# A change to a kernel

A Trainium2 kernel in raw Bass. Each change is traced through the code before it is run; then its result is given, and at the end why.

## The inputs

From the reference program:

~~~python
kernel_name = 'mk_seq_preln_d1_jaxref_r4_ec02d0'
~~~

The reference program's inputs, by name, type and shape:

~~~text
L0_attn_x: float32 [8, 1024, 256]
L0_attn_w_qkv: float32 [768, 256]
L0_attn_w_out: float32 [256, 256]
L0_attn_b_out: float32 [256]
L0_ffn_norm1_w: float32 [256]
L0_ffn_norm2_w: float32 [256]
L0_ffn_Wq: float32 [256, 256]
L0_ffn_Wdkv: float32 [128, 256]
L0_ffn_Wuk: float32 [256, 128]
L0_ffn_Wuv: float32 [256, 128]
L0_ffn_Wo: float32 [256, 256]
L0_ffn_ln_g: float32 [128]
L0_ffn_ln_b: float32 [128]
L0_ffn_gate_w: float32 [4, 256]
L0_ffn_gate_b: float32 [4]
L0_ffn_W1: float32 [4, 1024, 256]
L0_ffn_b1: float32 [4, 1024]
L0_ffn_W2: float32 [4, 256, 1024]
L0_ffn_b2: float32 [4, 256]
~~~

## The kernel

This version passes the check below. Parts that the changes do not touch are left out, as marked.

~~~python
from contextlib import ExitStack
import concourse.bass as bass
from concourse import mybir
P = 128
D = 256
HEADS, HD = 16, 16
LAT = 128
EXPERTS, HID = 4, 1024
B, T = 8, 1024
TT = T // P
DC = D // P
HC = HID // P
HALF = 512
GROUP = 4
GROUPS = HEADS // GROUP
VC = P // GROUP
PARTS = 3
TERMS = [(0, 0), (1, 0), (2, 0), (0, 1), (1, 1), (0, 2)]
STACK = len(TERMS) * HD
SCALE = 1.0 / 4.0
MASKED = -1e30
SLOTS = 3
F32 = mybir.dt.float32
BF16 = mybir.dt.bfloat16
ALU = mybir.AluOpType
ACT = mybir.ActivationFunctionType
AX_X = mybir.AxisListType.X
STEPS = []
# ... lines 29 to 32 left out
NSTEP = len(STEPS)
NALL = GROUPS * NSTEP
# ... lines 35 to 41 left out
        half = STEPS[i][0]
# ... lines 43 to 58 left out
def closes(s):
    i = s % NSTEP
    return i == NSTEP - 1 or STEPS[i + 1][0] != STEPS[i][0]
UNITS = [("q", 0), ("k", 0), ("q", 1), ("k", 1)]
NU = len(UNITS)
SCHED = [attention_schedule(0), attention_schedule(1)]
def plan_slots():
    uses = [("xt", 0, c) for c in range(DC)]
    uses += [("proj", 0, 0), ("proj", 0, 1)]
    for u in range(NU):
        uses.append(("swap", 0, u))
        if u + 2 < NU:
            uses.append(("proj", 0, u + 2))
    uses += [("v", 0, h) for h in range(2)]
    uses += [x for x in SCHED[0] if x[0] in ("num", "den")]
    uses += [("yt", 0, c) for c in range(DC)] + [("op", 0, h) for h in range(2)]
    uses += [("xt", 1, c) for c in range(DC)]
    uses += [("lat",), ("proj", 1, 0), ("proj", 1, 2), ("lt",), ("swap", 1, 0), ("swap", 1, 2)]
    uses += [("proj", 1, 1), ("proj", 1, 3), ("swap", 1, 1), ("swap", 1, 3)]
    uses += [("v", 1, h) for h in range(2)]
    uses += [x for x in SCHED[1] if x[0] in ("num", "max")]
    uses += [("yt", 1, c) for c in range(DC)] + [("op", 1, h) for h in range(2)]
    uses += [("xt", 2, c) for c in range(DC)]
    uses += [("gate",), ("oht",)] + [("b2", h) for h in range(2)]
    for e in range(EXPERTS):
        uses += [("h", e, h, n) for h in range(2) for n in range(HC // 2)]
        uses += [("y", e, h) for h in range(2)]
    return {key: n for n, key in enumerate(uses)}
ORDER = [[0, 1, 2, 3], [0, 2, 1, 3]]
SLOT = plan_slots()
BANK = {x: n for n, x in enumerate(x for a in range(2) for x in SCHED[a] if x[0] in ("ot", "mx"))}
HALVES = {x: n for n, x in enumerate(("pv", a, s) for a in range(2) for s in range(NALL) if closes(s))}
def jobs_before(a, n, rotated):
    return 2 * n + rotated if a == 0 else 2 * NU + n
def build(nc, x, wqkv, wout, bout, norms, wq, wdkv, wuk, wuv, wo, lnp, gate, gate_b, w1, b1, w2, b2,
          cos, sin, perm, ident_f, ident_b, mask_b, out):
    scratch = nc.dram_tensor("head_parts", (6, HEADS, PARTS, HD, T), BF16, kind="Internal").ap()
    max_scratch = nc.dram_tensor("max_parts", (2, PARTS, GROUP, T), BF16, kind="Internal").ap()
    with ExitStack() as ctx:
        def sb(name, shape, dt=F32):
            return ctx.enter_context(nc.sbuf_tensor(name, shape, dt))
        def sem(name):
            return ctx.enter_context(nc.semaphore(name))
        slots = [ctx.enter_context(nc.psum_tensor(f"slot{i}", [P, 2 * HALF], F32)) for i in range(SLOTS)]
        o_bank = ctx.enter_context(nc.psum_tensor("o_bank", [P, HALF], F32))
        t_bank = ctx.enter_context(nc.psum_tensor("t_bank", [P, HALF], F32))
# ... lines 105 to 113 left out
        gate_b_sb = sb("gate_b_sb", [P, EXPERTS])
        norms_sb = sb("norms_sb", [P, 2, DC])
        ln_sb = sb("ln_sb", [P, 2])
        b1_sb = sb("b1_sb", [P, EXPERTS, HC])
        b2_sb = sb("b2_sb", [EXPERTS, D])
        cos_sb = sb("cos_sb", [P, 2, T])
        sin_sb = sb("sin_sb", [P, 2, T])
        perm_sb = sb("perm_sb", [P, 2, P])
        idf = sb("idf", [P, P])
        idb = sb("idb", [P, P], BF16)
        mask_sb = sb("mask_sb", [P, 2, P], BF16)
        xs = sb("xs", [P, TT, D])
        xn = sb("xn", [P, TT, D])
        zs = sb("zs", [P, TT, D])
        xt = sb("xt", [P, DC, T])
        tmp = sb("tmp", [P, 4 * T])
# ... lines 130 to 135 left out
        plain = sb("plain", [P, 2, 2, GROUP * T], BF16)
        turned = sb("turned", [P, 2, 2, GROUP * T], BF16)
        prob = sb("prob", [P, 2, GROUP * HALF])
# ... lines 139 to 149 left out
        top = sb("top", [P, TT])
        onehot = sb("onehot", [P, TT, EXPERTS])
        oht = sb("oht", [EXPERTS, T])
        hidden = [prob[:, :, :].rearrange("p a n -> p (a n)"), tmp[:, :]]
        expert = [plain[:, i].rearrange("p a n -> p (a n)").bitcast(F32) for i in range(2)]
        s_const = sem("s_const")
        values_padded = sem("values_padded")
        ones_written = sem("ones_written")
# ... lines 158 to 163 left out
        normed = sem("normed")
# ... lines 165 to 168 left out
        onehot_ready = sem("onehot_ready")
        parts_out = [sem(f"parts_out{i}") for i in range(2)]
        stack_in = [sem(f"stack_in{i}") for i in range(2)]
        pv_done = sem("pv_done")
# ... lines 173 to 177 left out
        max_out = sem("max_out")
        max_in = [sem(f"max_in{i}") for i in range(2)]
        xr_done = sem("xr_done")
        w_landed = [sem(f"w_landed{i}") for i in range(2)]
        out_done = sem("out_done")
        in_loop = ([x_landed, v_step, var_ready, std_ready, normed, bias_added, cos_done,
                    rot_done, split_done, onehot_ready, pv_done, o_filled, o_drained, t_filled, t_drained,
                    max_split, max_out, xr_done, out_done] + slot_filled + slot_drained
                   + parts_out + stack_in + max_in + w_landed)
        def filled(eng, key):
            n = SLOT[key]
            eng.wait_ge(slot_filled[n % SLOTS], n // SLOTS + 1)
            return slots[n % SLOTS]
        def wait_drained(eng, key):
            n = SLOT[key]
            eng.wait_ge(slot_drained[n % SLOTS], n // SLOTS + 1)
        def drained(key):
            return slot_drained[SLOT[key] % SLOTS]
        consts = [(wqkv_sb, wqkv), (wout_sb, wout), (wq_sb, wq), (wdkv_sb, wdkv), (wuk_sb, wuk), (wuv_sb, wuv),
                  (wo_sb, wo), (gate_sb, gate), (bout_sb, bout), (gate_b_sb, gate_b), (norms_sb, norms),
                  (ln_sb, lnp), (b1_sb, b1), (b2_sb, b2), (cos_sb, cos), (sin_sb, sin), (perm_sb, perm),
                  (idf, ident_f), (idb, ident_b), (mask_sb, mask_b)]
        with nc.Block(no_gpsimd_drain=True) as block:
            @block.sync
            def _(sp):
                for dst, src in consts:
                    sp.dma_start(dst[:], src).then_inc(s_const, 16)
                sp.wait_ge(s_const, 16 * len(consts))
            @block.vector
            def _(dve):
                nc.vector.memset(vs[:], 0.0).then_inc(values_padded, 1)
                dve.wait_ge(values_padded, 1)
                nc.vector.memset(vs[:, :, :, HD:HD + 1], 1.0).then_inc(values_padded, 1)
                dve.wait_ge(values_padded, 2)
            @block.gpsimd
            def _(pool):
                for par in range(2):
                    nc.gpsimd.memset(turned[STACK:STACK + PARTS, par, 1, :], 1.0).then_inc(ones_written, 1)
                pool.wait_ge(ones_written, 2)
        with nc.Fori(0, B, 1) as b:
            with nc.Block(no_gpsimd_drain=True) as block:
                x_b = x[bass.ds(b, 1)].rearrange("b (t p) d -> p (b t) d", p=P)
                out_b = out[bass.ds(b, 1)].rearrange("b (t p) d -> p (b t) d", p=P)
                @block.sync
                def _(sp):
                    sp.dma_start(xs[:], x_b).then_inc(x_landed, 16)
                    def store_parts(a, n, rotated):
                        tensor, blk = UNITS[ORDER[a][n]]
                        job = jobs_before(a, n, rotated)
                        row = 4 * a + 2 * rotated * (1 - a) + (tensor == "k")
                        sp.wait_ge(split_done, job + 1)
                        for t in range(PARTS):
                            sp.dma_start(scratch[row, 8 * blk:8 * blk + 8, t],
                                         parts[:, job % 2, t, :]).then_inc(parts_out[job % 2], 16)
                    def load_stack(dst, row, g, side, par):
                        h0 = GROUP * g
                        at = 0
# ... lines 235 to 240 left out
                    def load_group(a, g):
                        par = g % 2
                        if a == 0:
                            if g >= 2:
                                sp.wait_ge(pv_done, NSTEP * (g - 1))
                            for par_out in range(2):
                                sp.wait_ge(parts_out[par_out], 16 * PARTS * (2 if g < 2 else 4))
                            for side in range(2):
                                load_stack(plain[:, par, side], side, g, side, par)
                                load_stack(turned[:, par, side], 2 + side, g, side, par)
                        else:
                            sp.wait_ge(pv_done, NSTEP * (GROUPS + g - 1))
                            for par_out in range(2):
                                sp.wait_ge(parts_out[par_out], 16 * PARTS * 6)
                            for side in range(2):
                                load_stack(turned[:, par, side], 4 + side, g, side, par)
# ... lines 257 to 263 left out
                        store_parts(0, n, 1)
                    load_group(0, 2)
                    load_group(0, 3)
                    def load_expert(e):
                        sp.dma_start(expert[e % 2][:, 0:DC * HID], w1[e]).then_inc(w_landed[e % 2], 16)
                        sp.dma_start(expert[e % 2][:, DC * HID:], w2[e]).then_inc(w_landed[e % 2], 16)
                    sp.wait_ge(pv_done, NALL)
                    load_expert(0)
                    load_expert(1)
                    for n in range(4):
                        store_parts(1, n, 1)
                    def move_max(g):
                        par = g % 2
                        sp.wait_ge(max_split, g + 1)
                        for t in range(PARTS):
                            sp.dma_start(max_scratch[par, t].rearrange("j (r n) -> (j r) n", n=P),
                                         mpart[:, t, :]).then_inc(max_out, 16)
                        sp.wait_ge(max_out, 16 * PARTS * (g + 1))
                        sp.dma_start(turned[STACK:STACK + PARTS, par, 0, :].rearrange("p (h n) -> p h n", h=GROUP),
                                     max_scratch[par]).then_inc(max_in[par], 16)
                    load_group(1, 0)
                    load_group(1, 1)
# ... lines 286 to 288 left out
                    move_max(2)
                    load_group(1, 3)
                    move_max(3)
                    for e in range(2, EXPERTS):
                        wait_drained(sp, ("y", e - 2, 1))
                        load_expert(e)
                    for h in range(2):
                        wait_drained(sp, ("y", EXPERTS - 1, h))
                    sp.dma_start(out_b, xs[:]).then_inc(out_done, 16)
                    sp.wait_ge(out_done, 16)
                @block.tensor
                def _(pe):
                    def take(key):
                        n = SLOT[key]
                        if n >= SLOTS:
                            pe.wait_ge(slot_drained[n % SLOTS], n // SLOTS)
                        return slots[n % SLOTS]
                    def give(key, ins):
                        ins.then_inc(slot_filled[SLOT[key] % SLOTS], 1)
                    def transposes(key, src):
                        slot = take(key)
                        for t in range(TT):
                            last = nc.tensor.transpose(slot[:, t * P:(t + 1) * P], src(t), idf[:])
                        give(key, last)
# ... lines 313 to 363 left out
                    def head(buf, par, side, j, rows):
                        return buf[0:rows, par, side, j * T:(j + 1) * T]
# ... lines 366 to 505 left out
                    give(("gate",), last)
                    pe.wait_ge(onehot_ready, 1)
                    slot = take(("oht",))
                    for t in range(TT):
                        last = nc.tensor.transpose(slot[0:EXPERTS, t * P:(t + 1) * P], onehot[:, t, :], idf[:])
                    give(("oht",), last)
                    wait_drained(pe, ("oht",))
                    for h in range(2):
                        slot = take(("b2", h))
                        for i in range(4):
                            t = 4 * h + i
                            last = nc.tensor.matmul(slot[:, i * D:(i + 1) * D], oht[:, t * P:(t + 1) * P], b2_sb[:],
                                                    start=True, stop=True)
                        give(("b2", h), last)
                    for e in range(EXPERTS):
                        pe.wait_ge(w_landed[e % 2], 32 * (e // 2 + 1))
                        for h in range(2):
                            cols = slice(h * HALF, (h + 1) * HALF)
                            for n in range(HC // 2):
                                slot = take(("h", e, h, n))
                                for k in range(2):
                                    at = (2 * n + k) * P
                                    for c in range(DC):
                                        last = nc.tensor.matmul(slot[:, k * HALF:(k + 1) * HALF],
                                                                expert[e % 2][:, c * HID + at:c * HID + at + P],
                                                                xt[:, c, cols], start=c == 0, stop=c == DC - 1)
                                give(("h", e, h, n), last)
                        for h in range(2):
                            wait_drained(pe, ("h", e, h, HC // 2 - 1))
                            slot = take(("y", e, h))
                            for i in range(4):
                                for n in range(HC):
                                    at = DC * HID + n * D
                                    last = nc.tensor.matmul(slot[:, i * D:(i + 1) * D],
                                                            hidden[h][:, n * HALF + i * P:n * HALF + (i + 1) * P],
                                                            expert[e % 2][:, at:at + D], start=n == 0, stop=n == HC - 1)
                            give(("y", e, h), last)
                @block.scalar
                def _(act):
                    def roots(n):
                        act.wait_ge(var_ready, n)
                        nc.scalar.activation(t8[:, 1, :], t8[:, 0, :], ACT.Sqrt).then_inc(std_ready, 1)
                    def evacuate_q(a, n):
                        u = ORDER[a][n]
                        if n >= 2:
                            filled(act, ("swap", a, ORDER[a][n - 2]))
                            act.wait_ge(cos_done, NU * a + n - 1)
                            if a == 0:
                                act.wait_ge(split_done, jobs_before(0, n - 2, 0) + 1)
                        slot = filled(act, ("proj", a, u))
                        nc.scalar.activation(qs[n % 2], slot[:], ACT.Copy).then_inc(drained(("proj", a, u)), 1)
                    def evacuate_v(a):
                        for h in range(2):
                            slot = filled(act, ("v", a, h))
                            nc.scalar.activation(vs[:, 4 * h:4 * h + 4, :, 0:HD],
                                                 slot[:].rearrange("p (t h d) -> p t h d", t=4, h=HEADS),
                                                 ACT.Copy).then_inc(drained(("v", a, h)), 1)
# ... lines 563 to 587 left out
                    slot = filled(act, ("yt", 0, 0))
                    nc.scalar.activation(xt[:, 0, :], slot[:], ACT.Copy).then_inc(drained(("yt", 0, 0)), 1)
                    roots(2)
                    roots(3)
                    slot = filled(act, ("xt", 1, 0))
                    nc.scalar.activation(xt[:, 0, :], slot[:], ACT.Copy,
                                         scale=norms_sb[:, 0, 0:1]).then_inc(drained(("xt", 1, 0)), 1)
                    roots(4)
                    for n in range(NU):
# ... lines 597 to 599 left out
                    slot = filled(act, ("yt", 1, 0))
                    nc.scalar.activation(xt[:, 0, :], slot[:], ACT.Copy).then_inc(drained(("yt", 1, 0)), 1)
                    roots(5)
                    slot = filled(act, ("xt", 2, 0))
                    nc.scalar.activation(xt[:, 0, :], slot[:], ACT.Copy,
                                         scale=norms_sb[:, 1, 0:1]).then_inc(drained(("xt", 2, 0)), 1)
                    for e in range(EXPERTS):
                        for h in range(2):
                            if e >= 1:
                                filled(act, ("y", e - 1, h))
                            for n in range(HC // 2):
                                slot = filled(act, ("h", e, h, n))
                                for k in range(2):
                                    at = 2 * n + k
                                    ins = nc.scalar.activation(hidden[h][:, at * HALF:(at + 1) * HALF],
                                                               slot[:, k * HALF:(k + 1) * HALF], ACT.Relu,
                                                               bias=b1_sb[:, e, at:at + 1])
                                ins.then_inc(drained(("h", e, h, n)), 1)
                @block.gpsimd
                def _(pool):
                    pool.wait_ge(normed, 1)
                    nc.gpsimd.tensor_tensor(xs[:], xs[:], bout_sb[:].unsqueeze(1).to_broadcast([P, TT, D]),
                                            ALU.add).then_inc(bias_added, 1)
                    def cosines(a, n):
                        u = ORDER[a][n]
                        wait_drained(pool, ("proj", a, u))
                        if NU * a + n >= 1:
                            pool.wait_ge(rot_done, NU * a + n)
                        nc.gpsimd.tensor_tensor(cosq, qs[n % 2], cos_sb[:, a, :], ALU.mult).then_inc(cos_done, 1)
                    for n in range(NU):
                        cosines(0, n)
                    for n in range(NU):
                        cosines(1, n)
                @block.vector
                def _(dve):
                    steps = [0]
                    def link(ins):
                        steps[0] += 1
                        ins.then_inc(v_step, 1)
                        dve.wait_ge(v_step, steps[0])
                    def token_stats(src):
                        for t in range(TT):
                            ins = nc.vector.bn_stats(stats[:, t, :], src(t))
                        link(ins)
                        for t in range(TT):
                            ins = nc.vector.bn_aggr(mv[:, t, :], stats[:, t, :])
                        link(ins)
                    def inverse_root(n, src, eps, dst):
                        nc.vector.tensor_scalar(t8[:, 0, :], src, eps, None, ALU.add).then_inc(var_ready, 1)
                        dve.wait_ge(std_ready, n)
                        link(nc.vector.reciprocal(dst, t8[:, 1, :]))
# ... lines 651 to 661 left out
                    def plain_parts(n):
                        wait_drained(dve, ("proj", 0, ORDER[0][n]))
                        split(0, n, 0, qs[n % 2])
# ... lines 665 to 714 left out
                    def residual(dst, key, h):
                        slot = filled(dve, key)
                        part = dst[:, 4 * h:4 * h + 4, :].rearrange("p t d -> p (t d)")
                        nc.vector.tensor_tensor(part, slot[:], part, ALU.add).then_inc(drained(key), 1)
                        wait_drained(dve, key)
# ... lines 720 to 727 left out
                    nc.vector.tensor_copy(xt[:, 1, :], slot[:]).then_inc(drained(("xt", 0, 1)), 1)
# ... lines 729 to 783 left out
                    nc.vector.tensor_tensor(logits[:], slot[:, 0:TT * EXPERTS].rearrange("p (t e) -> p t e", e=EXPERTS),
                                            gate_b_sb[:].unsqueeze(1).to_broadcast([P, TT, EXPERTS]),
                                            ALU.add).then_inc(drained(("gate",)), 1)
                    wait_drained(dve, ("gate",))
                    link(nc.vector.reduce_max(top[:], logits[:], AX_X))
                    link(nc.vector.tensor_tensor(onehot[:], logits[:], top[:].unsqueeze(2).to_broadcast([P, TT, EXPERTS]),
                                                 ALU.is_ge))
                    link(nc.vector.tensor_copy(top[:], onehot[:, :, 0]))
                    for e in range(1, EXPERTS):
                        ins = nc.vector.tensor_tensor(onehot[:, :, e], onehot[:, :, e], top[:], ALU.is_gt)
                        if e < EXPERTS - 1:
                            link(ins)
                            link(nc.vector.tensor_tensor(top[:], top[:], onehot[:, :, e], ALU.max))
                    ins.then_inc(onehot_ready, 1)
                    dve.wait_ge(onehot_ready, 1)
                    slot = filled(dve, ("oht",))
                    nc.vector.tensor_copy(oht[:], slot[0:EXPERTS, :]).then_inc(drained(("oht",)), 1)
                    dve.wait_ge(xr_done, 1)
                    for h in range(2):
                        residual(xs, ("b2", h), h)
                    for e in range(EXPERTS):
                        for h in range(2):
                            slot = filled(dve, ("y", e, h))
                            for i in range(4):
                                t = 4 * h + i
                                ins = nc.vector.scalar_tensor_tensor(
                                    out=xs[:, t, :], in0=slot[:, i * D:(i + 1) * D], scalar=onehot[:, t, e:e + 1],
                                    in1=xs[:, t, :], op0=ALU.mult, op1=ALU.add)
                                if i < 3:
                                    continue
                                ins.then_inc(drained(("y", e, h)), 1)
                            wait_drained(dve, ("y", e, h))
            for s in in_loop:
                nc.sync.sem_clear(s)
            nc.all_engine_barrier()
def kernel(L0_attn_x, L0_attn_w_qkv, L0_attn_w_out, L0_attn_b_out, L0_ffn_norm1_w, L0_ffn_norm2_w, L0_ffn_Wq,
# ... lines 820 to 825 left out
    def chunked(w):
        w = np.asarray(w)
        return np.ascontiguousarray(w.T.reshape(-1, P, w.shape[0]).transpose(1, 0, 2))
    def columns(v):
        v = np.asarray(v)
        v = v.reshape(*v.shape[:-1], -1, P)
        return np.ascontiguousarray(np.moveaxis(v, -1, 0))
    def every_partition(v):
        return np.ascontiguousarray(np.broadcast_to(np.asarray(v), (P, np.asarray(v).shape[-1])))
    f32 = np.float32
    half = HD // 2
# ... lines 837 to 846 left out
    cos = np.stack([np.cos(angle0), np.cos(angle1)], 1).astype(f32)
    sin = np.stack([np.sin(angle0) * sign0, np.sin(angle1) * sign1], 1).astype(f32)
    perm = np.zeros((P, 2, P), f32)
# ... lines 850 to 852 left out
    at = np.arange(P)
    keys_first = np.where(at[:, None] > at[None, :], MASKED, 0.0)
    mask = np.stack([keys_first, keys_first.T], 1)
    W1, W2 = np.asarray(L0_ffn_W1), np.asarray(L0_ffn_W2)
    arrays = {
        "x": np.asarray(L0_attn_x),
        "wqkv": chunked(L0_attn_w_qkv), "wout": chunked(L0_attn_w_out), "bout": every_partition(L0_attn_b_out),
# ... lines 860 to 862 left out
        "lnp": np.ascontiguousarray(np.stack([np.asarray(L0_ffn_ln_g), np.asarray(L0_ffn_ln_b)], 1)),
        "gate": chunked(L0_ffn_gate_w), "gate_b": every_partition(L0_ffn_gate_b),
        "w1": np.stack([chunked(W1[e]).reshape(P, -1) for e in range(EXPERTS)]),
        "b1": columns(L0_ffn_b1),
        "w2": np.stack([chunked(W2[e]).reshape(P, -1) for e in range(EXPERTS)]),
        "b2": np.asarray(L0_ffn_b2),
        "cos": cos, "sin": sin, "perm": perm,
        "ident_f": ident, "ident_b": ident.astype(ml_dtypes.bfloat16), "mask_b": mask.astype(ml_dtypes.bfloat16),
    }
    nc = bacc.Bacc("TRN2", target_bir_lowering=False, num_devices=1)
    args = {}
    for name, a in arrays.items():
        arrays[name] = a = np.ascontiguousarray(a)
        args[name] = nc.dram_tensor("in_" + name, a.shape, mybir.dt.from_np(a.dtype), kind="ExternalInput").ap()
    out = nc.dram_tensor("out_x", (B, T, D), F32, kind="ExternalOutput").ap()
# ... lines 878 to 881 left out
~~~

## The check

Each version is built for the chip and then run in the instruction-level simulator with its race detector on. The run must end, and the outputs must be finite and agree with the reference within bounds. A version can fail by a data race, a semaphore race, a deadlock, NaN or inf, wrong values, a read of memory that it has not written, or a refusal by the build. The simulator fills memory that was never written with NaN and refuses most reads of bytes that still belong to an earlier tile. The race detector takes semaphore waits and drains, with what follows from them, as order. Queue order serves between TensorE's matmuls and transposes, except in the row-tile case below; on another engine it does not order a compute instruction's write after an earlier compute instruction's read, whatever the distance. It also counts as data races, when nothing orders them, two engines on one PSUM bank and 32-partition quadrant, reads included; two matmuls from different row tiles of one tiling mode into one bank and quadrant; and two Pool instructions in which different Q7 cores both read or both write the same 16 partitions, the cores being counted from each operand's start partition. A wait on an engine's compute instruction covers its earlier compute instructions. Most reads of SBUF or PSUM bytes last written under another tensor's name are refused, padding included.

## Change 1, to the kernel above

~~~diff
--- before.py
+++ after.py
@@ -20,7 +20,12 @@
 SCALE = 1.0 / 4.0
 MASKED = -1e30
 SLOTS = 3
+UNROLL = 17
+TILES = -(-(B * TT + EXPERTS - 1) // UNROLL) * UNROLL
+GATHERED = 4
 F32 = mybir.dt.float32
+I32 = mybir.dt.int32
+U32 = mybir.dt.uint32
 BF16 = mybir.dt.bfloat16
 ALU = mybir.AluOpType
 ACT = mybir.ActivationFunctionType
@@ -80,9 +85,6 @@
     uses += [("yt", 1, c) for c in range(DC)] + [("op", 1, h) for h in range(2)]
     uses += [("xt", 2, c) for c in range(DC)]
     uses += [("gate",), ("oht",)] + [("b2", h) for h in range(2)]
-    for e in range(EXPERTS):
-        uses += [("h", e, h, n) for h in range(2) for n in range(HC // 2)]
-        uses += [("y", e, h) for h in range(2)]
     return {key: n for n, key in enumerate(uses)}
 ORDER = [[0, 1, 2, 3], [0, 2, 1, 3]]
 SLOT = plan_slots()
@@ -91,7 +93,15 @@
 def jobs_before(a, n, rotated):
     return 2 * n + rotated if a == 0 else 2 * NU + n
 def build(nc, x, wqkv, wout, bout, norms, wq, wdkv, wuk, wuv, wo, lnp, gate, gate_b, w1, b1, w2, b2,
-          cos, sin, perm, ident_f, ident_b, mask_b, out):
+          cos, sin, perm, ident_f, ident_b, mask_b, before, starts, tile_ids, token_ids, no_token, zero_row, out):
+    rows = nc.dram_tensor("rows", (B * T + 1, 2 * D), F32, kind="Internal").ap()
+    chosen = nc.dram_tensor("chosen", (B, P, TT, EXPERTS), F32, kind="Internal").ap()
+    build_sequences(nc, x, wqkv, wout, bout, norms, wq, wdkv, wuk, wuv, wo, lnp, gate, gate_b, b2,
+                    cos, sin, perm, ident_f, ident_b, mask_b, rows, chosen)
+    build_experts(nc, rows, chosen, norms, w1, b1, w2, ident_f, before, starts, tile_ids, token_ids, no_token,
+                  zero_row, out)
+def build_sequences(nc, x, wqkv, wout, bout, norms, wq, wdkv, wuk, wuv, wo, lnp, gate, gate_b, b2,
+                    cos, sin, perm, ident_f, ident_b, mask_b, rows, chosen):
     scratch = nc.dram_tensor("head_parts", (6, HEADS, PARTS, HD, T), BF16, kind="Internal").ap()
     max_scratch = nc.dram_tensor("max_parts", (2, PARTS, GROUP, T), BF16, kind="Internal").ap()
     with ExitStack() as ctx:
@@ -114,7 +124,6 @@
         gate_b_sb = sb("gate_b_sb", [P, EXPERTS])
         norms_sb = sb("norms_sb", [P, 2, DC])
         ln_sb = sb("ln_sb", [P, 2])
-        b1_sb = sb("b1_sb", [P, EXPERTS, HC])
         b2_sb = sb("b2_sb", [EXPERTS, D])
         cos_sb = sb("cos_sb", [P, 2, T])
         sin_sb = sb("sin_sb", [P, 2, T])
@@ -150,8 +159,6 @@
         top = sb("top", [P, TT])
         onehot = sb("onehot", [P, TT, EXPERTS])
         oht = sb("oht", [EXPERTS, T])
-        hidden = [prob[:, :, :].rearrange("p a n -> p (a n)"), tmp[:, :]]
-        expert = [plain[:, i].rearrange("p a n -> p (a n)").bitcast(F32) for i in range(2)]
         s_const = sem("s_const")
         values_padded = sem("values_padded")
         ones_written = sem("ones_written")
@@ -178,12 +185,11 @@
         max_out = sem("max_out")
         max_in = [sem(f"max_in{i}") for i in range(2)]
         xr_done = sem("xr_done")
-        w_landed = [sem(f"w_landed{i}") for i in range(2)]
         out_done = sem("out_done")
         in_loop = ([x_landed, v_step, var_ready, std_ready, normed, bias_added, cos_done,
                     rot_done, split_done, onehot_ready, pv_done, o_filled, o_drained, t_filled, t_drained,
                     max_split, max_out, xr_done, out_done] + slot_filled + slot_drained
-                   + parts_out + stack_in + max_in + w_landed)
+                   + parts_out + stack_in + max_in)
         def filled(eng, key):
             n = SLOT[key]
             eng.wait_ge(slot_filled[n % SLOTS], n // SLOTS + 1)
@@ -195,7 +201,7 @@
             return slot_drained[SLOT[key] % SLOTS]
         consts = [(wqkv_sb, wqkv), (wout_sb, wout), (wq_sb, wq), (wdkv_sb, wdkv), (wuk_sb, wuk), (wuv_sb, wuv),
                   (wo_sb, wo), (gate_sb, gate), (bout_sb, bout), (gate_b_sb, gate_b), (norms_sb, norms),
-                  (ln_sb, lnp), (b1_sb, b1), (b2_sb, b2), (cos_sb, cos), (sin_sb, sin), (perm_sb, perm),
+                  (ln_sb, lnp), (b2_sb, b2), (cos_sb, cos), (sin_sb, sin), (perm_sb, perm),
                   (idf, ident_f), (idb, ident_b), (mask_sb, mask_b)]
         with nc.Block(no_gpsimd_drain=True) as block:
             @block.sync
@@ -217,7 +223,8 @@
         with nc.Fori(0, B, 1) as b:
             with nc.Block(no_gpsimd_drain=True) as block:
                 x_b = x[bass.ds(b, 1)].rearrange("b (t p) d -> p (b t) d", p=P)
-                out_b = out[bass.ds(b, 1)].rearrange("b (t p) d -> p (b t) d", p=P)
+                rows_b = rows[0:B * T].rearrange("(b t p) c -> b p t c", b=B, p=P)[bass.ds(b, 1)].rearrange("b p t c -> (b p) t c")
+                chosen_b = chosen[bass.ds(b, 1)].rearrange("b p t e -> (b p) t e")
                 @block.sync
                 def _(sp):
                     sp.dma_start(xs[:], x_b).then_inc(x_landed, 16)
@@ -264,12 +271,6 @@
                         store_parts(0, n, 1)
                     load_group(0, 2)
                     load_group(0, 3)
-                    def load_expert(e):
-                        sp.dma_start(expert[e % 2][:, 0:DC * HID], w1[e]).then_inc(w_landed[e % 2], 16)
-                        sp.dma_start(expert[e % 2][:, DC * HID:], w2[e]).then_inc(w_landed[e % 2], 16)
-                    sp.wait_ge(pv_done, NALL)
-                    load_expert(0)
-                    load_expert(1)
                     for n in range(4):
                         store_parts(1, n, 1)
                     def move_max(g):
@@ -289,13 +290,14 @@
                     move_max(2)
                     load_group(1, 3)
                     move_max(3)
-                    for e in range(2, EXPERTS):
-                        wait_drained(sp, ("y", e - 2, 1))
-                        load_expert(e)
+                    sp.wait_ge(normed, 3)
+                    sp.dma_start(rows_b[:, :, 0:D], xn[:]).then_inc(out_done, 16)
+                    sp.wait_ge(onehot_ready, 1)
+                    sp.dma_start(chosen_b, onehot[:]).then_inc(out_done, 16)
                     for h in range(2):
-                        wait_drained(sp, ("y", EXPERTS - 1, h))
-                    sp.dma_start(out_b, xs[:]).then_inc(out_done, 16)
-                    sp.wait_ge(out_done, 16)
+                        wait_drained(sp, ("b2", h))
+                    sp.dma_start(rows_b[:, :, D:2 * D], xs[:]).then_inc(out_done, 16)
+                    sp.wait_ge(out_done, 48)
                 @block.tensor
                 def _(pe):
                     def take(key):
@@ -517,29 +519,6 @@
                             last = nc.tensor.matmul(slot[:, i * D:(i + 1) * D], oht[:, t * P:(t + 1) * P], b2_sb[:],
                                                     start=True, stop=True)
                         give(("b2", h), last)
-                    for e in range(EXPERTS):
-                        pe.wait_ge(w_landed[e % 2], 32 * (e // 2 + 1))
-                        for h in range(2):
-                            cols = slice(h * HALF, (h + 1) * HALF)
-                            for n in range(HC // 2):
-                                slot = take(("h", e, h, n))
-                                for k in range(2):
-                                    at = (2 * n + k) * P
-                                    for c in range(DC):
-                                        last = nc.tensor.matmul(slot[:, k * HALF:(k + 1) * HALF],
-                                                                expert[e % 2][:, c * HID + at:c * HID + at + P],
-                                                                xt[:, c, cols], start=c == 0, stop=c == DC - 1)
-                                give(("h", e, h, n), last)
-                        for h in range(2):
-                            wait_drained(pe, ("h", e, h, HC // 2 - 1))
-                            slot = take(("y", e, h))
-                            for i in range(4):
-                                for n in range(HC):
-                                    at = DC * HID + n * D
-                                    last = nc.tensor.matmul(slot[:, i * D:(i + 1) * D],
-                                                            hidden[h][:, n * HALF + i * P:n * HALF + (i + 1) * P],
-                                                            expert[e % 2][:, at:at + D], start=n == 0, stop=n == HC - 1)
-                            give(("y", e, h), last)
                 @block.scalar
                 def _(act):
                     def roots(n):
@@ -603,18 +582,6 @@
                     slot = filled(act, ("xt", 2, 0))
                     nc.scalar.activation(xt[:, 0, :], slot[:], ACT.Copy,
                                          scale=norms_sb[:, 1, 0:1]).then_inc(drained(("xt", 2, 0)), 1)
-                    for e in range(EXPERTS):
-                        for h in range(2):
-                            if e >= 1:
-                                filled(act, ("y", e - 1, h))
-                            for n in range(HC // 2):
-                                slot = filled(act, ("h", e, h, n))
-                                for k in range(2):
-                                    at = 2 * n + k
-                                    ins = nc.scalar.activation(hidden[h][:, at * HALF:(at + 1) * HALF],
-                                                               slot[:, k * HALF:(k + 1) * HALF], ACT.Relu,
-                                                               bias=b1_sb[:, e, at:at + 1])
-                                ins.then_inc(drained(("h", e, h, n)), 1)
                 @block.gpsimd
                 def _(pool):
                     pool.wait_ge(normed, 1)
@@ -801,18 +768,268 @@
                     dve.wait_ge(xr_done, 1)
                     for h in range(2):
                         residual(xs, ("b2", h), h)
-                    for e in range(EXPERTS):
-                        for h in range(2):
-                            slot = filled(dve, ("y", e, h))
-                            for i in range(4):
-                                t = 4 * h + i
-                                ins = nc.vector.scalar_tensor_tensor(
-                                    out=xs[:, t, :], in0=slot[:, i * D:(i + 1) * D], scalar=onehot[:, t, e:e + 1],
-                                    in1=xs[:, t, :], op0=ALU.mult, op1=ALU.add)
-                                if i < 3:
-                                    continue
-                                ins.then_inc(drained(("y", e, h)), 1)
-                            wait_drained(dve, ("y", e, h))
+            for s in in_loop:
+                nc.sync.sem_clear(s)
+            nc.all_engine_barrier()
+def build_experts(nc, rows, chosen, norms, w1, b1, w2, ident_f, before, starts, tile_ids, token_ids, no_token,
+                  zero_row, out):
+    table = nc.dram_tensor("token_of_slot", (P * TILES, 1), U32, kind="Internal").ap()
+    out_rows = out.rearrange("b t d -> (b t) d")
+    NT = B * TT
+    with ExitStack() as ctx:
+        def sb(name, shape, dt=F32):
+            return ctx.enter_context(nc.sbuf_tensor(name, shape, dt))
+        def sem(name):
+            return ctx.enter_context(nc.semaphore(name))
+        def pb(name, shape):
+            return ctx.enter_context(nc.psum_tensor(name, shape, F32))
+        h_ps = pb("h_ps", [P, HID])
+        ht_ps = pb("ht_ps", [P, HC, P])
+        y_ps = [pb(f"y_ps{i}", [P, HALF]) for i in range(2)]
+        x_ps = [pb(f"x_ps{i}", [P, HALF]) for i in range(2)]
+        w1_sb = sb("w1_sb", [P, EXPERTS, DC * HID])
+        w2_sb = sb("w2_sb", [P, EXPERTS, HC * D])
+        b1_sb = sb("b1_sb", [P, EXPERTS, HID])
+        norms_sb = sb("norms2_sb", [P, 2, DC])
+        idf = sb("idf2", [P, P])
+        before_sb = sb("before_sb", [P, 2, P])
+        starts_sb = sb("starts_sb", [P, NT])
+        tile_ids_sb = sb("tile_ids_sb", [P, TILES])
+        token_ids_sb = sb("token_ids_sb", [P, NT], U32)
+        oh = sb("oh", [P, NT, EXPERTS])
+        upto = [sb(f"upto{i}", [P, NT, EXPERTS]) for i in range(2)]
+        slot_of = sb("slot_of", [P, NT, EXPERTS])
+        passed = sb("passed", [P, EXPERTS, NT])
+        tiles = sb("tiles", [P, EXPERTS])
+        ends = sb("ends", [P, EXPERTS])
+        first = sb("first", [P, EXPERTS])
+        slot_f = sb("slot_f", [P, NT])
+        slot_i = sb("slot_i", [P, NT], I32)
+        slot_lo = sb("slot_lo", [P, NT], I32)
+        slot_hi = sb("slot_hi", [P, NT], I32)
+        place = sb("place", [P, NT], U32)
+        tile_expert_f = sb("tile_expert_f", [P, TILES])
+        tile_expert = sb("tile_expert", [P, TILES], I32)
+        tokens = sb("tokens", [P, TILES], U32)
+        now = sb("now", [P, UNROLL], U32)
+        xg = sb("xg", [P, GATHERED, 2 * D])
+        xgt = sb("xgt", [P, 2, DC * P])
+        hs = sb("hs", [P, 2, HID])
+        hst = sb("hst", [P, 2, HC, P])
+        yo = sb("yo", [P, GATHERED, D])
+        s_const = sem("s_const2")
+        w_landed = sem("w_landed")
+        table_cleared = sem("table_cleared")
+        ranked = sem("ranked")
+        d_step = sem("d_step")
+        placed = sem("placed")
+        scattered = sem("scattered")
+        tokens_in = sem("tokens_in")
+        experts_ready = sem("experts_ready")
+        now_ready = sem("now_ready")
+        gathered = [sem(f"gathered{i}") for i in range(GATHERED)]
+        stored = [sem(f"stored{i}") for i in range(GATHERED)]
+        x_turned = sem("x_turned")
+        x_drained = sem("x_drained")
+        h_made = sem("h_made")
+        h_drained = sem("h_drained")
+        h_turned = sem("h_turned")
+        ht_drained = sem("ht_drained")
+        y_made = sem("y_made")
+        y_added = sem("y_added")
+        consts = [(norms_sb, norms), (idf, ident_f), (before_sb, before), (starts_sb, starts),
+                  (tile_ids_sb, tile_ids), (token_ids_sb, token_ids)]
+        with nc.Block() as block:
+            @block.sync
+            def _(sp):
+                for dst, src in consts:
+                    sp.dma_start(dst[:], src).then_inc(s_const, 16)
+                sp.dma_start(oh[:].rearrange("p (b t) e -> p b t e", b=B),
+                             chosen.rearrange("b p t e -> p b t e")).then_inc(s_const, 16)
+                sp.dma_start(table.rearrange("(p t) o -> p (t o)", p=P), no_token).then_inc(table_cleared, 16)
+                sp.dma_start(rows[B * T:B * T + 1], zero_row).then_inc(table_cleared, 16)
+                for e in range(EXPERTS):
+                    sp.dma_start(w1_sb[:, e], w1[e]).then_inc(w_landed, 16)
+                    sp.dma_start(w2_sb[:, e], w2[e]).then_inc(w_landed, 16)
+                sp.dma_start(b1_sb[:], b1).then_inc(w_landed, 16)
+                sp.wait_ge(scattered, 16 * NT)
+                sp.dma_start(tokens[:], table.rearrange("(p t) o -> p (t o)", p=P)).then_inc(tokens_in, 16)
+                sp.wait_ge(tokens_in, 16)
+            @block.tensor
+            def _(pe):
+                pe.wait_ge(s_const, 16 * (len(consts) + 1))
+                oh_flat = oh[:].rearrange("p t e -> p (t e)")
+                nc.tensor.matmul(h_ps[:, 0:NT * EXPERTS], before_sb[:, 0, :], oh_flat, start=True, stop=True)
+                nc.tensor.matmul(h_ps[:, HALF:HALF + NT * EXPERTS], before_sb[:, 1, :], oh_flat,
+                                 start=True, stop=True).then_inc(ranked, 1)
+            @block.vector
+            def _(dve):
+                steps = [0]
+                def link(ins):
+                    steps[0] += 1
+                    ins.then_inc(d_step, 1)
+                    dve.wait_ge(d_step, steps[0])
+                dve.wait_ge(ranked, 1)
+                rank = h_ps[:, 0:NT * EXPERTS].rearrange("p (t e) -> p t e", e=EXPERTS)
+                total = h_ps[:, HALF:HALF + NT * EXPERTS].rearrange("p (t e) -> p t e", e=EXPERTS)
+                a, z = upto
+                link(nc.vector.tensor_copy(a[:], total))
+                n = 1
+                while n < NT:
+                    nc.vector.tensor_copy(z[:, 0:n, :], a[:, 0:n, :])
+                    link(nc.vector.tensor_tensor(z[:, n:, :], a[:, n:, :], a[:, 0:NT - n, :], ALU.add))
+                    a, z = z, a
+                    n *= 2
+                link(nc.vector.tensor_tensor(passed[:], starts_sb[:].unsqueeze(1).to_broadcast([P, EXPERTS, NT]),
+                                             a[:, NT - 1, :].unsqueeze(2).to_broadcast([P, EXPERTS, NT]), ALU.is_lt))
+                link(nc.vector.reduce_sum(tiles[:], passed[:], AX_X))
+                link(nc.vector.tensor_copy(ends[:], tiles[:]))
+                for e in range(1, EXPERTS):
+                    link(nc.vector.tensor_tensor(ends[:, e:e + 1], ends[:, e - 1:e], tiles[:, e:e + 1], ALU.add))
+                link(nc.vector.tensor_tensor(first[:], ends[:], tiles[:], ALU.subtract))
+                link(nc.vector.tensor_scalar(first[:], first[:], float(P), None, ALU.mult))
+                link(nc.vector.tensor_tensor(slot_of[:], total, a[:], ALU.subtract))
+                link(nc.vector.tensor_tensor(slot_of[:], rank, slot_of[:], ALU.subtract))
+                link(nc.vector.tensor_tensor(slot_of[:], slot_of[:], first[:].unsqueeze(1).to_broadcast([P, NT, EXPERTS]),
+                                             ALU.add))
+                link(nc.vector.tensor_tensor(slot_of[:], slot_of[:], oh[:], ALU.mult))
+                link(nc.vector.reduce_sum(slot_f[:], slot_of[:], AX_X))
+                link(nc.vector.tensor_copy(slot_i[:], slot_f[:]))
+                link(nc.vector.tensor_scalar(slot_lo[:], slot_i[:], P - 1, None, ALU.bitwise_and))
+                link(nc.vector.tensor_scalar(slot_hi[:], slot_i[:], P.bit_length() - 1, None, ALU.logical_shift_right))
+                nc.vector.scalar_tensor_tensor(out=place[:], in0=slot_lo[:], scalar=float(TILES), in1=slot_hi[:],
+                                               op0=ALU.mult, op1=ALU.add).then_inc(placed, 1)
+                link(nc.vector.tensor_scalar(tile_expert_f[:], tile_ids_sb[:], ends[:, 0:1], None, ALU.is_ge))
+                for e in range(1, EXPERTS - 1):
+                    link(nc.vector.scalar_tensor_tensor(out=tile_expert_f[:], in0=tile_ids_sb[:], scalar=ends[:, e:e + 1],
+                                                        in1=tile_expert_f[:], op0=ALU.is_ge, op1=ALU.add))
+                nc.vector.tensor_copy(tile_expert[:], tile_expert_f[:]).then_inc(experts_ready, 1)
+                dve.wait_ge(experts_ready, 1)
+            @block.gpsimd
+            def _(pool):
+                pool.wait_ge(placed, 1)
+                pool.wait_ge(table_cleared, 32)
+                for t in range(NT):
+                    pool.indirect_dma_start(table, bass.IndirectOffsetOnAxis(ap=place[:, t:t + 1], axis=0),
+                                            token_ids_sb[:, t:t + 1], None).then_inc(scattered, 16)
+        in_loop = ([now_ready, x_turned, x_drained, h_made, h_drained, h_turned, ht_drained, y_made, y_added])
+        def over_rounds(r, i, n):
+            return r * (16 * len(range(i, UNROLL, GATHERED))) + 16 * n
+        with nc.Fori(0, TILES // UNROLL, 1) as r:
+            with nc.Block() as block:
+                @block.gpsimd
+                def _(pool):
+                    def gather(k):
+                        if k >= GATHERED:
+                            pool.wait_ge(y_added, k - GATHERED + 1)
+                        pool.indirect_dma_start(
+                            xg[:, k % GATHERED, :], None, rows,
+                            bass.IndirectOffsetOnAxis(ap=now[:, k:k + 1], axis=0)).then_inc(gathered[k % GATHERED], 16)
+                    def store(k):
+                        pool.wait_ge(y_added, k + 1)
+                        pool.indirect_dma_start(
+                            out_rows, bass.IndirectOffsetOnAxis(ap=now[:, k:k + 1], axis=0),
+                            yo[:, k % GATHERED, :], None, bounds_check=B * T - 1,
+                            oob_is_err=False).then_inc(stored[k % GATHERED], 16)
+                    nc.gpsimd.tensor_copy(now[:], tokens[:, bass.ds(r * UNROLL, UNROLL)]).then_inc(now_ready, 1)
+                    pool.wait_ge(now_ready, 1)
+                    for k in range(GATHERED):
+                        gather(k)
+                    for k in range(UNROLL):
+                        store(k)
+                        if k + GATHERED < UNROLL:
+                            gather(k + GATHERED)
+                    for i in range(GATHERED):
+                        pool.wait_ge(stored[i], over_rounds(r, i, len(range(i, UNROLL, GATHERED))))
+                @block.tensor
+                def _(pe):
+                    def turn_x(k):
+                        pe.wait_ge(gathered[k % GATHERED], over_rounds(r, k % GATHERED, k // GATHERED + 1))
+                        if k >= 2:
+                            pe.wait_ge(x_drained, k - 1)
+                        for c in range(DC):
+                            last = nc.tensor.transpose(x_ps[k % 2][:, c * P:(c + 1) * P],
+                                                       xg[:, k % GATHERED, c * P:(c + 1) * P], idf[:])
+                        last.then_inc(x_turned, 1)
+                    def hidden(k, e):
+                        pe.wait_ge(x_drained, k + 1)
+                        if k >= 1:
+                            pe.wait_ge(h_drained, k)
+                        for half in range(2):
+                            for c in range(DC):
+                                w = w1_sb[:, bass.ds(e, 1), c * HID + half * HALF:c * HID + (half + 1) * HALF]
+                                last = nc.tensor.matmul(h_ps[:, half * HALF:(half + 1) * HALF],
+                                                        xgt[:, k % 2, c * P:(c + 1) * P],
+                                                        w.rearrange("p e n -> p (e n)"), start=c == 0, stop=c == DC - 1)
+                        last.then_inc(h_made, 1)
+                    def turn_h(k):
+                        pe.wait_ge(h_drained, k + 1)
+                        if k >= 1:
+                            pe.wait_ge(ht_drained, k)
+                        for c in range(HC):
+                            last = nc.tensor.transpose(ht_ps[:, c, :], hs[:, k % 2, c * P:(c + 1) * P], idf[:])
+                        last.then_inc(h_turned, 1)
+                    def outputs(k, e):
+                        pe.wait_ge(ht_drained, k + 1)
+                        if k >= 2:
+                            pe.wait_ge(y_added, k - 1)
+                        for c in range(HC):
+                            w = w2_sb[:, bass.ds(e, 1), c * D:(c + 1) * D]
+                            last = nc.tensor.matmul(y_ps[k % 2][:, 0:D], hst[:, k % 2, c, :],
+                                                    w.rearrange("p e n -> p (e n)"), start=c == 0, stop=c == HC - 1)
+                        last.then_inc(y_made, 1)
+                    experts = {}
+                    turn_x(0)
+                    pe.wait_ge(w_landed, 16 * (2 * EXPERTS + 1))
+                    for k in range(UNROLL + 1):
+                        if k < UNROLL:
+                            experts[k] = pe.value_load(tile_expert[0:1, bass.ds(r * UNROLL + k, 1)], min_val=0,
+                                                       max_val=EXPERTS - 1)
+                            if k + 1 < UNROLL:
+                                turn_x(k + 1)
+                            hidden(k, experts[k])
+                        if k >= 1:
+                            outputs(k - 1, experts[k - 1])
+                        if k < UNROLL:
+                            turn_h(k)
+                @block.scalar
+                def _(act):
+                    def move_x(k):
+                        act.wait_ge(x_turned, k + 1)
+                        if k >= 2:
+                            act.wait_ge(h_made, k - 1)
+                        for c in range(DC):
+                            ins = nc.scalar.activation(xgt[:, k % 2, c * P:(c + 1) * P], x_ps[k % 2][:, c * P:(c + 1) * P],
+                                                       ACT.Copy, scale=norms_sb[:, 1, c:c + 1])
+                        ins.then_inc(x_drained, 1)
+                    move_x(0)
+                    for k in range(UNROLL):
+                        if k + 1 < UNROLL:
+                            move_x(k + 1)
+                        act.wait_ge(h_turned, k + 1)
+                        if k >= 2:
+                            act.wait_ge(y_made, k - 1)
+                        nc.scalar.activation(hst[:, k % 2], ht_ps[:], ACT.Relu).then_inc(ht_drained, 1)
+                @block.vector
+                def _(dve):
+                    dve.wait_ge(w_landed, 16 * (2 * EXPERTS + 1))
+                    for k in range(UNROLL + 1):
+                        if k < UNROLL:
+                            e = dve.value_load(tile_expert[0:1, bass.ds(r * UNROLL + k, 1)], min_val=0,
+                                               max_val=EXPERTS - 1)
+                            dve.wait_ge(h_made, k + 1)
+                            if k >= 2:
+                                dve.wait_ge(h_turned, k - 1)
+                            nc.vector.tensor_tensor(hs[:, k % 2, :], h_ps[:],
+                                                    b1_sb[:, bass.ds(e, 1), :].rearrange("p e n -> p (e n)"),
+                                                    ALU.add).then_inc(h_drained, 1)
+                        if k >= 1:
+                            j = k - 1
+                            dve.wait_ge(y_made, j + 1)
+                            if j >= GATHERED:
+                                dve.wait_ge(stored[j % GATHERED], over_rounds(r, j % GATHERED, j // GATHERED))
+                            nc.vector.tensor_tensor(yo[:, j % GATHERED, :], y_ps[j % 2][:, 0:D],
+                                                    xg[:, j % GATHERED, D:2 * D], ALU.add).then_inc(y_added, 1)
             for s in in_loop:
                 nc.sync.sem_clear(s)
             nc.all_engine_barrier()
@@ -853,6 +1070,9 @@
     at = np.arange(P)
     keys_first = np.where(at[:, None] > at[None, :], MASKED, 0.0)
     mask = np.stack([keys_first, keys_first.T], 1)
+    before = np.stack([at[:, None] < at[None, :], np.ones((P, P), bool)], 1).astype(f32)
+    NT = B * TT
+    token_ids = (at[:, None] + P * np.arange(NT)[None, :]).astype(np.uint32)
     W1, W2 = np.asarray(L0_ffn_W1), np.asarray(L0_ffn_W2)
     arrays = {
         "x": np.asarray(L0_attn_x),
@@ -863,9 +1083,12 @@
         "lnp": np.ascontiguousarray(np.stack([np.asarray(L0_ffn_ln_g), np.asarray(L0_ffn_ln_b)], 1)),
         "gate": chunked(L0_ffn_gate_w), "gate_b": every_partition(L0_ffn_gate_b),
         "w1": np.stack([chunked(W1[e]).reshape(P, -1) for e in range(EXPERTS)]),
-        "b1": columns(L0_ffn_b1),
+        "b1": np.broadcast_to(np.asarray(L0_ffn_b1), (P, EXPERTS, HID)),
         "w2": np.stack([chunked(W2[e]).reshape(P, -1) for e in range(EXPERTS)]),
         "b2": np.asarray(L0_ffn_b2),
+        "before": before, "starts": every_partition(np.arange(NT, dtype=f32) * P),
+        "tile_ids": every_partition(np.arange(TILES, dtype=f32)), "token_ids": token_ids,
+        "no_token": np.full((P, TILES), B * T, np.uint32), "zero_row": np.zeros((1, 2 * D), f32),
         "cos": cos, "sin": sin, "perm": perm,
         "ident_f": ident, "ident_b": ident.astype(ml_dtypes.bfloat16), "mask_b": mask.astype(ml_dtypes.bfloat16),
     }
~~~

### Trace

1. The diff, hunk by hunk.
- Constants: `UNROLL = 17`, `TILES`, `GATHERED = 4`, I32 and U32.
- `plan_slots` loses the `h` and `y` keys.
- `build` splits in two, with DRAM `rows` (8193 x 512) and `chosen` (8,128,8,4).
- Sequence phase: `b1_sb`, `hidden`, `expert` and `w_landed` go; views `rows_b` and `chosen_b` come; SP loses the expert loads and their waits and stores `xn`, `onehot`, `xs`; expert work leaves PE, ACT and DVE.
- `build_experts`: new SBUF, PSUM and semaphores; a routing block; a loop of four rounds of 17 tiles.
- Host: `before`, `starts`, ids, `no_token`, `zero_row`, broadcast `b1`.

2. Sizes. `TILES` = ceil(67/17)*17 = 68. With 8192 tokens over four experts, the rounded tile counts sum to at most 67, so every slot is below 68*128. PSUM: `h_ps` 2 banks, `ht_ps` 2, `y_ps` 2, `x_ps` 2, which is exactly 8, after the first ExitStack has closed. SBUF is near 120 KiB, with `w1_sb` and `w2_sb` at 32 KiB each and `b1_sb` at 16.

3. Removed waits on SP. `sp.wait_ge(pv_done, NALL)` stood before `store_parts(1, n, 1)`. Does anything then run too early? `store_parts` waits `split_done`, and its rows for a=1 are 4 and 5, apart from rows 0 to 3. `load_group(1, 0)` waits `NSTEP * 3` and `load_group(1, 1)` waits `NSTEP * 4`, which cover the last readers of each parity (groups 2 and 3). The removed wait guarded `plain`, which the a=1 branch does not load. Closed by `sp.wait_ge(pv_done, NSTEP * (GROUPS + g - 1))`.

4. New stores. `onehot` goes out after `onehot_ready`, `xs` after both `b2` drains, and SP waits `out_done` 48 = 3*16 before the block ends. `xn` waits `normed` 3. The increments of `normed` and any later write of `xn` are in left-out lines; no guess is made. The printed order has three `xt` transposes, and the third carries the scale `norms_sb[:, 1, ...]`, the same scale that `move_x` now applies.

5. Layout. `oh[p, 8b+t]` is token 1024b+128t+p, and `token_ids[p, n]` = p+128n, so they agree with `rows` as "(b t p) c". `rows_b` merges b and p with b of size 1; the stride of a size-1 dim has no effect, though the builder's acceptance is not printed.

6. Routing arithmetic. `before[k, m]` = k<m, so the first matmul gives the rank within a column and the second gives column totals. Each is 256 columns in its own bank. Doubling runs n = 1, 2, 4, 8, 16, 32. The unlinked copy into `z[:, 0:n]` is followed by the linked add; waiting for that covers the earlier copy, before the swap reuses the buffer. `slot_of` = rank-(total-inclusive)+first, masked by `oh` and summed. At total 8192, `passed` counts 64, since 8064<8192. Each instruction has at most one PSUM tensor input, as the Trainium skill's PSUM page requires. Values are small integers, exact in fp32.

7. Table. `slot_lo` = s&127 and `slot_hi` = s>>7; `place` = lo*68+hi matches the `(p t)` read. Pool waits `placed` and `table_cleared` 32, the full total of two DMAs. 64 scatters give `scattered` 1024 and SP waits exactly that. Destinations are unique. Could a detector see scatters into one table as overlapping? Addresses differ element by element; how the detector sees indirect destinations is not printed, so it remains a risk.

8. Who writes constants first? PE waits `s_const` 112 = 7*16. DVE follows `ranked` and Pool follows `placed`, so both inherit it. ACT reads `norms_sb` only after the block's end. Weights have no wait in the first block; PE and DVE wait `w_landed` 144 = 9*16 in each round, and it is not cleared.

9. Semaphores of the first phase. `s_const`, `values_padded` and `ones_written` are not in `in_loop` and end nonzero. Would a reused number let `s_const2` pass at once? Whether leaving `nc.semaphore()` clears or reuses the number is not in the lines. This stays open as behaviour of the builder, and no verdict rests on it.

10. First trips of a round. PE: `turn_x(0)`, weights, `turn_x(1)`, `hidden(0)`, `turn_h(0)`; then `turn_x(2)`, `hidden(1)`, `outputs(0)`, `turn_h(1)`. `hidden(1)` wants `h_drained` 1, which DVE gives before any y work. `turn_h(1)` wants `h_drained` 2, needing only `h_made` 2. `outputs(0)` wants `ht_drained` 1; ACT first does `move_x(1)`, whose `x_turned` 2 was issued before. No cycle.

11. Middle trip, k=8. `turn_x(9)` needs gather 9, issued after store 5, needing `y_added` 6; `outputs(5)` was issued in trip 6. `turn_h(8)` needs `h_drained` 9, hence DVE past y(6), whose `outputs(6)` was in trip 7. y(6) also waits `stored[2]` for tile 2, already stored. At k=17 PE does only `outputs(16)` and DVE y(16). The order holds.

12. Buffer reuse. `hs` parity is freed by `h_turned >= k-1`, `xgt` by `h_made >= k-1`, `hst` by `y_made >= k-1`, `y_ps` by `y_added >= k-1`, `x_ps` by `x_drained >= k-1`; each count names tile k-2. The single `h_ps` and `ht_ps` wait for tile k-1's drain. Different engines therefore never share a bank at once.

13. Cumulative DMA semaphores. `range(0, 17, 4)` has 5 members and the other indices have 4, so a round adds 80 or 64. For r=2, k=16: wait 160+80 = 240, the fifth gather. Can two increments meet one wait? Gather k+4 is issued after `y_added` k+1, which follows `turn_x(k)` and its wait. Store k+4 follows y(k+4), which waited for store k. The skill's DMA page warns about two DMAs in flight sharing one semaphore; here each index has one.

14. Round ends. Pool waits for every `stored[i]`, so `yo` and `now` are free. Compute semaphores are cleared after the block, before the all-engine barrier. `gathered` and `stored` stay, matching `over_rounds`.

15. Padding. Empty slots hold 8192: the gather reads the written zero row, and the scatter drops them by `bounds_check=B * T - 1`. `tile_expert` lies in 0..3. `w1_sb` and `w2_sb` slices match `chunked`. Bias is added before transposition, Relu after; the order gives the same values.

16. Weighing. No printed line yields a fault. The riskiest new access is the reuse of `xg` and `yo` under asynchronous DMA, closed by `pool.wait_ge(y_added, k - GATHERED + 1)` and the `stored` wait. The residue is the semaphore reuse of step 9, the register-valued waits and the unseen `normed` count. The forecast is a pass.

Verdict before the run: it passes the check (chance of passing: 70 in 100).

### Result

The version passed the check.

## Why change 1 passed

A near version failed with a semaphore race:

~~~text
SemaphoreRace: Pool (I-7444) drains, which waits for semaphore $145 gathered1 to reach 128, the software DGE's count for the DMAs it queued on it, but the semaphore is at 64 after being decremented or cleared without a dma_reset: on hardware Pool is still waiting (dma_reset the semaphore before clearing it).
~~~

From that version to this one:

~~~diff
--- before.py
+++ after.py
@@ -913,6 +913,7 @@
                     pool.indirect_dma_start(table, bass.IndirectOffsetOnAxis(ap=place[:, t:t + 1], axis=0),
                                             token_ids_sb[:, t:t + 1], None).then_inc(scattered, 16)
-        in_loop = ([now_ready, x_turned, x_drained, h_made, h_drained, h_turned, ht_drained, y_made, y_added]
-                   + gathered + stored)
+        in_loop = ([now_ready, x_turned, x_drained, h_made, h_drained, h_turned, ht_drained, y_made, y_added])
+        def over_rounds(r, i, n):
+            return r * (16 * len(range(i, UNROLL, GATHERED))) + 16 * n
         with nc.Fori(0, TILES // UNROLL, 1) as r:
             with nc.Block() as block:
@@ -940,10 +941,9 @@
                             gather(k + GATHERED)
                     for i in range(GATHERED):
-                        n = len(range(i, UNROLL, GATHERED))
-                        pool.wait_ge(stored[i], 16 * n)
+                        pool.wait_ge(stored[i], over_rounds(r, i, len(range(i, UNROLL, GATHERED))))
                 @block.tensor
                 def _(pe):
                     def turn_x(k):
-                        pe.wait_ge(gathered[k % GATHERED], 16 * (k // GATHERED + 1))
+                        pe.wait_ge(gathered[k % GATHERED], over_rounds(r, k % GATHERED, k // GATHERED + 1))
                         if k >= 2:
                             pe.wait_ge(x_drained, k - 1)
@@ -1028,5 +1028,5 @@
                             dve.wait_ge(y_made, j + 1)
                             if j >= GATHERED:
-                                dve.wait_ge(stored[j % GATHERED], 16 * (j // GATHERED))
+                                dve.wait_ge(stored[j % GATHERED], over_rounds(r, j % GATHERED, j // GATHERED))
                             nc.vector.tensor_tensor(yo[:, j % GATHERED, :], y_ps[j % 2][:, 0:D],
                                                     xg[:, j % GATHERED, D:2 * D], ALU.add).then_inc(y_added, 1)
~~~

The easiest place to break was the set of semaphores that the Pool queue's indirect DMAs increment inside the round loop. `gathered[i]` and `stored[i]` are raised by 16 per DMA, and the near version listed them in `in_loop`, so `nc.sync.sem_clear(s)` cleared them after each round. The message gives the rule: the software DGE keeps its own count of the DMAs queued on a semaphore, and a Pool drain waits for that count unless a `dma_reset` came before the clear.

The numbers fit. Index 1 has members 1, 5, 9, 13, so a round adds 4*16 = 64. After the second round the DGE's count is 128, while the cleared semaphore stands at 64, and Pool would still be waiting.

This version keeps both lists out of `in_loop` and lets the counts grow. The waits grow with them through `return r * (16 * len(range(i, UNROLL, GATHERED))) + 16 * n`: 80 per round for index 0, 64 for the others. The round's block is `nc.Block()`, without `no_gpsimd_drain=True`; likely its closing drain is the one named. With neither list cleared, count and semaphore agree at each drain.

On a chip. No chip run of this version is shown, and a pass in the simulator leaves that open.

The trace in hindsight. The forecast was right. Step 13 recounted the growing waits (80 or 64 a round, 240 for r=2, k=16) correctly, and step 14 named the deciding choice: "`gathered` and `stored` stay, matching `over_rounds`". Neither gave the reason, that a clear without `dma_reset` leaves the software DGE's count ahead of the semaphore; that rule comes from the message.

Step 11's "`turn_h(8)` needs `h_drained` 9, hence DVE past y(6)" holds: DVE's trip 8 adds the bias for tile 8 after trip 7, whose y is y(6), and `outputs(6)` was in PE's trip 7.

The pass settles the doubts of steps 5, 7 and 9 for the check. Step 4's `normed` count rested on left-out lines.

To carry over. When a loop clears its semaphores each round, check whether any is incremented by DMAs issued from Pool: a `dma_reset` before the clear serves, as the message says, or, if its total over all rounds stays at most 65,535, the semaphore can be left uncleared, with every wait on it, on each engine, adding the earlier rounds' counts.
